# A change to a kernel

A Trainium2 kernel in raw Bass. Each change is traced through the code before it is run; then its result is given, and at the end why.

## The inputs

The reference program's inputs, by name, type and shape:

~~~text
x: float32 [8, 1024, 512]
condB_zX: float32 [8]
condB_zY: float32 [8]
condB_zR: float32 [8]
itok_B_0_2: int32 [8]
itok_B_0_7: int32 [8]
itok_B_0_6: int32 [8]
L1_cond_W1: float32 [512, 128]
L1_cond_b1: float32 [128]
L1_cond_v: float32 [128]
L2_cond_weight: float32 [8, 512, 512]
L2_cond_bias: float32 [8, 512]
L3_cond_down_w: float32 [8, 512, 128]
L3_cond_down_b: float32 [8, 128]
L3_cond_up_w: float32 [8, 128, 512]
L3_cond_up_b: float32 [8, 512]
L3_cond_ln_g: float32 [8, 512]
L3_cond_ln_b: float32 [8, 512]
~~~

## The kernel

This version passes the check below. Parts that the changes do not touch are left out, as marked.

~~~python
from contextlib import ExitStack
import numpy as np
import concourse.bass as bass
from concourse import mybir
F32 = mybir.dt.float32
F32R = mybir.dt.float32r
I32 = mybir.dt.int32
ALU = mybir.AluOpType
ACT = mybir.ActivationFunctionType
AX = mybir.AxisListType
P = 128
BIG = -1.0e30
EPS = 1e-5
TABLE = 4
Z_X, Z_Y, CENTRE, MINUS_R = range(TABLE)
def wait_past(eng, sem, count):
    if isinstance(count, int) and count <= 0:
        return
    eng.wait_ge(sem, count)
class Chain:
    def __init__(self, sem, per_batch):
        self.sem, self.per_batch, self.n = sem, per_batch, 0
# ... lines 23 to 30 left out
def build(nc, x, condB_zX, condB_zY, condB_zR, itok_B_0_2, itok_B_0_7, itok_B_0_6,
          L1_W1, L1_b1, L1_v, L2_w, L2_b, L3_dw, L3_db, L3_uw, L3_ub, L3_g, L3_b, out):
    B, S, D = x.shape
    A = L1_W1.shape[1]
    NJ = S // P
    KD = D // P
# ... lines 37 to 44 left out
    with ExitStack() as ctx:
        def sb(name, shape, dt=F32):
            return ctx.enter_context(nc.sbuf_tensor(name, shape, dt))
        def ps(name, cols):
            return ctx.enter_context(nc.psum_tensor(name, [P, cols], F32))
        def sem(name):
            return ctx.enter_context(nc.semaphore(name))
        ident = sb("ident", [P, P])
        masks = sb("masks", [P, 3, MASK])
        ones = sb("ones", [P, P])
# ... lines 55 to 71 left out
        x2f = sb("x2f", [P, 2, S])
        x1, x1t, x2h, x2l = [], [], [], []
        for q in range(2):
# ... lines 75 to 79 left out
            x2h.append(sb(f"x2h{q}", [P, KD, S], F32R))
        wn_wd = sb("wn_wd", [P, KD + 1, D])
        wn = wn_wd[:, 0:KD, :]
        wd = wn_wd[:, KD, :].rearrange("p (k a) -> p k a", a=P)
# ... lines 84 to 86 left out
        vh = sb("vh", [P, KD, P], F32R)
        vl = sb("vl", [P, KD, P], F32R)
        wu = sb("wu", [P, D])
        wuh = sb("wuh", [P, 2, D], F32R)
        wul = sb("wul", [P, 2, D], F32R)
# ... lines 92 to 97 stand in the diff
        up_row = sb("up_row", [P, D])
        zf = x2f[:, 0, :]
# ... lines 100 to 119 left out
        front_ps = ctx.enter_context(nc.psum_tensor("front_ps", [P, NF, 512], F32))
        pair_a = front_ps[:, 0:2, :].rearrange("p b n -> p (b n)")
        pair_b = front_ps[:, 2:4, :].rearrange("p b n -> p (b n)")
        cbank = front_ps[:, 4, :]
        hidden_ps = (cbank, pair_a[:, 0:512])
        scalars = pair_a[:, 0:3 * B]
        row_ps = [ys[0][:, :], ys[1][:, :], ys[2][:, :], cbank] * 2
        W_PARTS = ((0, 1), (2,), (3,))
        w_ps = (pair_b, cbank, pair_a[:, 0:D])
        w0_ps = (ys[0], ys[1], ys[2], ys[0])
# ... lines 130 to 136 stand in the diff
        NG = len(GROUPS)
        off = [0]
# ... lines 139 to 168 left out
        ones_made = sem("ones_made")
        scalars_ps = sem("scalars_ps")
# ... lines 171 to 176 stand in the diff
        mask_loaded = sem("mask_loaded")
        up_loaded = sem("up_loaded")
# ... lines 179 to 191 left out
        sb_read = sem("sb_read")
# ... lines 193 to 206 left out
        x2h_ready = sem("x2h_ready")
        x2l_ready = sem("x2l_ready")
        wn_ready = sem("wn_ready")
        v_ps = sem("v_ps")
# ... lines 211 to 216 stand in the diff
        banks_cleared = sem("banks_cleared")
        wtl_ready = sem("wtl_ready")
# ... lines 219 to 252 left out
        def blk(j):
            return slice(j * P, (j + 1) * P)
# ... lines 255 to 265 left out
        def _(sp):
# ... lines 267 to 322 left out
            def load_linear(n):
                subject, profile, _ = tokens[n]
# ... lines 325 to 331 stand in the diff
                    "s (k p) -> p (s k)", p=P), allow_slow_non_contiguous=True).then_inc(wt_loaded, 16)
                wait_past(sp, bz_ready, n)
                sp.dma_start(bd_col[:, :], L3_db[bass.ds(profile, 1), :].rearrange("s p -> p s")
                             ).then_inc(wt_loaded, 16)
# ... lines 336 to 350 left out
            def opening():
# ... lines 352 to 359 left out
                load_linear(0)
# ... lines 361 to 368 left out
                load_scale(0)
# ... lines 370 to 379 stand in the diff
                load_next_tokens(2)
# ... lines 381 to 390 stand in the diff
                    load_next_tokens(m + 1)
# ... lines 392 to 395 left out
        def _(pool):
# ... lines 397 to 435 left out
            def add_below(m, c):
                r0, size = c * 2 * P, 2 * P
                pool.wait_ge(above_loaded[c], 16 * ABOVE_DMAS[c] * m)
                def add(dst, lo, hi):
# ... lines 440 to 444 left out
                    pool.dma_start(dst, src, accum_op=ALU.add).then_inc(below_added[c], 16)
# ... lines 446 to 452 left out
            def left_and_right(m, c):
                pool.wait_ge(halo, NC * m + c + 1)
                wait_past(pool, l0_done, NC * m + c - 1)
                pool.tensor_tensor(xd[:, c % 2, :, :], xn[:, c, :, 0:D], xn[:, c, :, 2:D + 2],
                                   ALU.add).then_inc(pool_a, 1)
            def start_sum(n):
                pool.wait_ge(row_loaded, 48 * n + 48)
                row = start_row[:, n % 2, :]
                pool.tensor_tensor(row, row, up_row[:, :], ALU.add).then_inc(start_ready, 1)
            def rest_difference(n):
                pool.wait_ge(row_loaded, 48 * n + 48)
                row = rest_row[:, n % 2, :]
                pool.tensor_tensor(row, row, up_row[:, :], ALU.subtract).then_inc(rest_ready, 1)
# ... lines 466 to 470 left out
            def finish(b, t):
                pool.wait_ge(scaled, NJ * b + t + 1)
                pool.wait_ge(base_stored[t % XB], 16 * (NJ // XB * b + t // XB) + 32)
                pool.dma_start(out[bass.ds(b, 1), blk(t), :].rearrange("b p d -> p (b d)"),
                               o_sb[:, t % OB, :], accum_op=ALU.add).then_inc(stored[t % OB], 16)
            def rest_up(n, q):
                pool.wait_ge(wuh_ready, n + 1)
                pool.tensor_tensor(wul[:, q, :], wu[:, :], wuh[:, q, :].bitcast(F32),
                                   ALU.subtract).then_inc(wul_ready, 1)
            def rest_x2(n, q, k):
                pool.wait_ge(x2h_ready, KD * n + k + 1)
                pool.wait_ge(x2s, NG * (KD * n + k + 1))
                pool.tensor_tensor(x2l[q][:, k, :], x2f[:, k % 2, :], x2h[q][:, k, :].bitcast(F32),
                                   ALU.subtract).then_inc(x2l_ready, 1)
# ... lines 485 to 487 left out
            def first():
# ... lines 489 to 492 left out
                left_and_right(1, 1)
                add_below(1, 2)
                add_below(1, 3)
                left_and_right(1, 2)
                start_sum(0)
# ... lines 498 to 504 stand in the diff
            def steady(b, n, m, q):
                if m is not None:
# ... lines 507 to 513 left out
                rest_up(n, q)
# ... lines 515 to 559 left out
        def _(pe):
            mm = pe.matmul
# ... lines 562 to 580 left out
            def fill(bank):
                pe.wait_ge(edges_clear, 1)
                mm(bank, filler[:, 0:P], filler, start=True, stop=True).then_inc(rows_filled, 1)
# ... lines 584 to 586 left out
            def spread_scalars():
                pe.wait_ge(scalars_in, 16 * SCALAR_DMAS)
                pe.wait_ge(ones_made, 1)
                mm(scalars, ones[0:1, :], raw3[0:1, :, :].rearrange("p q b -> p (q b)"), start=True, stop=True
                   ).then_inc(scalars_ps, 1)
            def sum_sides(t):
                pe.wait_ge(rows_seeded, t + 1)
                if t == 0:
                    pe.wait_ge(sides_made, 1)
                mm(row_ps[t], sides, xn[:, t // 2, t % 2, 1:D + 1], start=False, stop=False, skip_group_check=True)
            def sum_ends(t):
                if t == 0:
                    pe.wait_ge(ends_ready, 1)
                    pe.wait_ge(edges_split, 2)
                mm(row_ps[t], ends[:, t, :], edge_parts, start=False, stop=True, skip_group_check=True
                   ).then_inc(rows_summed, 1)
            def score_hidden(n, q, h):
# ... lines 604 to 610 left out
                for k in range(KD):
                    ins = mm(hidden_ps[h], w1[:, k, :], x1t[q][:, k, half(h)],
                             start=k == 0, stop=k == KD - 1)
                ins.then_inc(h_ps, 1)
            def spread_scores(n, h):
                pe.wait_ge(th_ready, 2 * n + h + 1)
                pe.wait_ge(x1t_ready, NC * n + 3)
                mm(pair_b[:, half(h)], v_col[:, 0:1].to_broadcast([P, P]), th[:, half(h)], start=True, stop=True
                   ).then_inc(sc_ps, 1)
            def scores_by_row(n):
                pe.wait_ge(th_ready, 2 * n + 2)
                for j in range(NJ):
                    ins = mm(SN[:, j:j + 1], th[:, blk(j)], v_col[:, :], start=True, stop=True)
# ... lines 624 to 638 stand in the diff
                pe.wait_ge(ex_ready, n + 1)
                mm(ZG, ones[:, :], E_ROW, start=True, stop=True).then_inc(g_ps, 1)
            def transpose_w(n, part):
                if part == 0:
                    pe.wait_ge(x2s, KD * NG * (n + 1))
                for hb in W_PARTS[part]:
                    if hb == 3:
                        pe.wait_ge(zf_ready, 4 * n + 4)
                    for ob in range(KD):
                        ins = pe.transpose(w_ps[part][:, (hb - W_PARTS[part][0]) * D + ob * P:
                                                      (hb - W_PARTS[part][0]) * D + (ob + 1) * P],
                                           wn[:, ob, blk(hb)], ident[:, :])
                ins.then_inc(wt_ps, 1)
            def transpose_first_w(hb):
                pe.wait_ge(wn_ready, 1)
                pe.wait_ge(rows_taken, NJ)
                if hb == 3:
                    pe.wait_ge(wtl_ready, 1)
                for ob in range(KD):
                    ins = pe.transpose(w0_ps[hb][:, blk(ob)], wn[:, ob, blk(hb)], ident[:, :])
                ins.then_inc(wt_ps, 1)
            def clear_banks():
                pe.wait_ge(wtl_ready, 4)
                for t in range(YB):
                    ins = mm(ys[t][:, :], ends[0:1, 3, :], zh[0:1, 0:D], start=True, stop=True)
# ... lines 664 to 677 stand in the diff
            def pool_blocks(n, q, k, groups):
                for g in groups:
# ... lines 680 to 689 left out
                    for j in range(j0, j1):
                        o = (j - j0) * (P + 1)
                        ins = mm(front_ps[:, GROUP_BANK[k % 2][g], o:o + P + 1], x1[q][:, k, j, :],
                                 pt[:, j, :], start=True, stop=True)
                if g == NG - 1:
                    ins.then_inc(p_mm, 1)
# ... lines 696 to 702 stand in the diff
                        ins = split_product(pair_a[:, half(h)], (
                            (vh[:, k, :], x2h[q][:, k, half(h)]), (vl[:, k, :], x2h[q][:, k, half(h)]),
                            (vh[:, k, :], x2l[q][:, k, half(h)])), k == 0, k == KD - 1)
                    if k == KD - 1:
                        ins.then_inc(z_ps, 1)
            def linear(b, q, t):
                y = bank(b, t)
                pe.wait_ge(y_seeded, NJ * b + t + 1)
                for k in range(KD):
                    if t == 0 and (k != 1 or b == 0):
                        pe.wait_ge(wtl_ready, w_parts(b) + ((1, 1, 2, 3) if b else (1, 2, 3, 4))[k])
                    ins = split_product(y[:, :], (
                        (x2h[q][:, k, blk(t)], wth[:, k, :]), (x2h[q][:, k, blk(t)], wtl[:, k, :]),
                        (x2l[q][:, k, blk(t)], wth[:, k, :])), False, k == KD - 1)
                ins.then_inc(y_ps, 1)
            def adapter_up(b, q, t):
# ... lines 719 to 724 left out
                ins = split_product(y[:, :], (
                    (zh[:, blk(t)], wuh[:, q, :]), (zh[:, blk(t)], wul[:, q, :]),
                    (zl[:, blk(t)], wuh[:, q, :])), False, True)
                ins.then_inc(u_ps, 1)
            def opening():
                fill(ys[0][:, :])
                keep_warm()
                spread_scalars()
                fill(ys[1][:, :])
                fill(ys[2][:, :])
                fill(cbank)
                sum_sides(0)
                keep_warm()
                sum_sides(1)
                sum_ends(0)
                sum_sides(2)
                sum_ends(1)
                sum_sides(3)
                sum_ends(2)
                sum_ends(3)
                transpose_x1(0, 0, 0)
                sum_sides(4)
                sum_ends(4)
                transpose_x1(0, 0, 1)
                sum_sides(5)
                sum_ends(5)
                sum_sides(6)
                sum_ends(6)
                sum_sides(7)
                sum_ends(7)
# ... lines 755 to 758 left out
                spread_scores(0, 0)
                spread_scores(0, 1)
                transpose_first_w(0)
                transpose_first_w(1)
                scores_by_row(0)
                transpose_first_w(2)
                block_sums(0)
                down_through_w(0)
# ... lines 767 to 774 stand in the diff
                pool_blocks(0, 0, 1, (0, 1))
                pool_blocks(0, 0, 1, (2,))
                pool_blocks(0, 0, 2, (0, 1))
                pool_blocks(0, 0, 2, (2,))
                pool_blocks(0, 0, 3, (0, 1))
                pool_blocks(0, 0, 3, (2,))
                clear_banks()
                adapter_down(0, 0)
                linear(0, 0, 0)
                transpose_x1(1, 1, 0)
                transpose_x1(1, 1, 1)
                linear(0, 0, 1)
# ... lines 787 to 794 left out
                scores_by_row(1)
                linear(0, 0, 2)
                block_sums(1)
                down_through_w(1)
                adapter_up(0, 0, 2)
                linear(0, 0, 3)
                transpose_p(1, 0)
            def steady(b, n, m, q):
                transpose_alpha(n)
                transpose_p(n, 1)
# ... lines 805 to 810 left out
                linear(b, 1 - q, 4)
# ... lines 812 to 814 left out
                linear(b, 1 - q, 5)
# ... lines 816 to 863 left out
        def _(act):
            def copy(dst, src):
                return act.activation(dst, src, ACT.Identity)
            def reflect(m, c):
                act.wait_ge(x_loaded[c], 16 * m + 16)
                copy(xn[:, c, :, 0:D + 2:D + 1], xn[:, c, :, 2:D:D - 3]).then_inc(halo, 1)
            def scale_rows(m, c):
                act.wait_ge(below_added[c], 16 * BELOW_DMAS[c] * m)
                act.activation(xu[:, c, :, :], xu[:, c, :, :], ACT.Identity,
                               scale=scalar(Z_Y, m)).then_inc(scaled_rows, 1)
# ... lines 874 to 882 left out
            def scale_edges():
# ... lines 884 to 886 left out
                act.activation(edges_y, edges, ACT.Identity, scale=zy).then_inc(edges_scaled, 1)
                act.activation(edge_parts[0:EDGE, :], edges, ACT.Identity, scale=zy).then_inc(edges_split, 1)
# ... lines 889 to 892 left out
            def seed_rows(c):
# ... lines 894 to 897 left out
                for j in range(2):
                    act.activation(row_ps[2 * c + j], xd[:, c % 2, j, :], ACT.Identity,
                                   scale=scalar(Z_X, 0)).then_inc(rows_seeded, 1)
            def centre(m, c):
                act.wait_ge(around, NC * (m - 1) + c + 1)
                act.activation(xd[:, c % 2, :, :], xn[:, c, :, 1:D + 1], ACT.Identity,
                               bias=scalar(CENTRE, m), scale=scalar(MINUS_R, m)
                               ).then_inc(c_done, 1)
# ... lines 906 to 911 left out
            def hidden(n, h):
                wait_past(act, p_mm, KD * n)
                act.wait_ge(h_ps, 2 * n + h + 1)
                act.activation(th[:, half(h)], hidden_ps[h], ACT.Tanh,
                               bias=b1_col[:, 0:1]).then_inc(th_ready, 1)
# ... lines 917 to 920 left out
            def row_exps(n):
                act.wait_ge(negm_ready, n + 1)
                for j in range(NJ):
                    ins = act.activation(pn[:, blk(j)], pn[:, blk(j)], ACT.Exp, bias=NEGM[:, j:j + 1],
                                         accum_out=ZD[:, j:j + 1])
                ins.then_inc(p_exp, 1)
# ... lines 927 to 933 stand in the diff
                act.wait_ge(wt_ps, w_parts(n) + part + 1)
                wait_past(act, y_ps, NJ * n)
                copy(wth[:, lo:hi, :], w_ps[part].rearrange("p (k q) -> p k q", k=hi - lo)
                     ).then_inc(wth_ready, 1)
            def round_first_w(hb):
                act.wait_ge(wt_ps, hb + 1)
                copy(wth[:, hb, :], w0_ps[hb][:, :]).then_inc(wth_ready, 1)
            def round_up(n, q):
                act.wait_ge(up_loaded, 16 * n + 16)
                wait_past(act, y_free, NJ * (n - 1))
                copy(wuh[:, q, :], wu[:, :]).then_inc(wuh_ready, 1)
# ... lines 945 to 950 left out
            def keep_alpha(n):
                act.wait_ge(al_ps, n + 1)
                wait_past(act, x2s, KD * NG * n)
                copy(alb[:, :], pair_b[:, :]).then_inc(alb_ready, 1)
            def round_x2(n, q, k):
                act.wait_ge(x2s, NG * (KD * n + k + 1))
                copy(x2h[q][:, k, :], x2f[:, k % 2, :]).then_inc(x2h_ready, 1)
            def adapter_relu(n, h):
                act.wait_ge(bz_ready, n + 1)
                act.wait_ge(z_ps, 2 * n + h + 1)
                wait_past(act, u_ps, NJ * n - NJ // 2 + h * (NJ // 2))
                act.activation(zf[:, half(h)], pair_a[:, half(h)], ACT.Relu,
                               bias=bz[:, 0:1]).then_inc(zf_ready, 1)
                act.activation(zh[:, half(h)], pair_a[:, half(h)], ACT.Relu,
                               bias=bz[:, 0:1]).then_inc(zf_ready, 1)
            def seed(b, t):
                act.wait_ge(start_ready, b + 1)
                if NJ * b + t < YB:
                    act.wait_ge(banks_cleared, 1)
                else:
                    act.wait_ge(y_free, NJ * b + t - YB + 1)
                copy(bank(b, t)[:, :], start_row[:, b % 2, :]).then_inc(y_seeded, 1)
            def scale(b, t):
                o = o_sb[:, t % OB, :]
                act.wait_ge(rstd_ready, NJ * b + t + 1)
                act.wait_ge(y_free, NJ * b + t + 1)
                act.activation(o, o, ACT.Identity, scale=rstd[:, t % OB:t % OB + 1]).then_inc(scaled, 1)
            def store_base(b, t):
                act.wait_ge(x3_ready, NJ * b + t + 1)
                act.dma_start(out[bass.ds(b, 1), blk(t), :].rearrange("b p d -> p (b d)"),
                              x3[:, t % XB, :]).then_inc(base_stored[t % XB], 16)
            def store_last(t):
                act.wait_ge(last_sum, t - FIRST_LAST + 1)
                act.dma_start(out[LAST:LAST + 1, blk(t), :].rearrange("b p d -> p (b d)"),
                              o_sb[:, t % OB, :]).then_inc(last_stored[t % OB], 16)
            def opening():
                load_scalars()
                load_edges()
                reflect(0, 0)
                square(0)
                square(1)
                seed_rows(0)
                reflect(0, 1)
                scale_edges()
                reflect(0, 2)
                seed_rows(1)
                seed_rows(2)
                reflect(0, 3)
                square(2)
                seed_rows(3)
                square(3)
                keep_x1t(0, 0, 0)
# ... lines 1003 to 1005 left out
                hidden(0, 0)
                hidden(0, 1)
# ... lines 1008 to 1010 left out
                round_first_w(2)
            def first():
                reflect(1, 0)
                reflect(1, 1)
                small_exps(0)
                row_exps(0)
                scale_rows(1, 0)
                round_v(0)
                scale_rows(1, 1)
                reflect(1, 2)
                centre(1, 0)
                keep_p(0, 0)
                keep_p(0, 1)
                keep_alpha(0)
                round_first_w(3)
                round_x2(0, 0, 0)
                round_x2(0, 0, 1)
                round_x2(0, 0, 2)
                round_x2(0, 0, 3)
                scale_rows(1, 2)
                centre(1, 1)
                reflect(1, 3)
                seed(0, 0)
                seed(0, 1)
                adapter_relu(0, 0)
                scale_rows(1, 3)
                adapter_relu(0, 1)
                seed(0, 2)
                centre(1, 2)
                keep_x1t(1, 1, 0)
                keep_x1t(1, 1, 1)
                centre(1, 3)
                round_up(1, 1)
                keep_x1t(1, 1, 2)
                keep_x1t(1, 1, 3)
                store_base(0, 1)
                hidden(1, 0)
                scale(0, 0)
                seed(0, 3)
                hidden(1, 1)
                store_base(0, 0)
            def steady(b, n, m, q):
                if m is not None:
                    reflect(m, 0)
                small_exps(n)
                if m is not None:
                    reflect(m, 1)
                row_exps(n)
                round_v(n)
                keep_p(n, 0)
                store_base(b, 2)
                keep_alpha(n)
                keep_p(n, 1)
                seed(b, 4)
                scale(b, 1)
                if m is not None:
                    reflect(m, 2)
# ... lines 1068 to 1141 left out
        def _(dve):
# ... lines 1143 to 1146 left out
            def clear_tiles():
                dve.memset(filler, 0.0).then_inc(edges_clear, 1)
                dve.memset(edges, 0.0).then_inc(edges_clear, 1)
                dve.memset(ones[:, :], 1.0).then_inc(ones_made, 1)
                dve.memset(ends_f, 0.0).then_inc(edges_clear, 1)
                dve.wait_ge(strip_made, 1)
                dve.tensor_tensor(beside, strip[:, 0:P], strip[:, 2:P + 2],
                                  ALU.add).then_inc(beside_made, 1)
            def write_table():
# ... lines 1156 to 1164 left out
                centre = table[:, CENTRE, :]
# ... lines 1166 to 1168 left out
                dve.tensor_tensor(centre, centre, zr, ALU.add).then_inc(table_made, 1)
                dve.wait_ge(table_made, 1)
            def make_sides():
                dve.wait_ge(beside_made, 1)
                dve.tensor_scalar(beside, beside, scalar(Z_Y, 0), None, ALU.mult).then_inc(beside_made, 1)
                dve.wait_ge(beside_made, 2)
                dve.scalar_tensor_tensor(out=sides, in0=strip[:, 1:P + 1], scalar=scalar(CENTRE, 0),
                                         in1=beside, op0=ALU.mult, op1=ALU.add).then_inc(sides_made, 1)
            def make_ends():
                dve.wait_ge(ends_made, 1)
                dve.tensor_copy(ends, ends_f).then_inc(ends_ready, 1)
            def split_edges():
                dve.wait_ge(edges_scaled, 1)
                dve.wait_ge(edges_split, 1)
                dve.tensor_tensor(edge_parts[EDGE:2 * EDGE, :], edges_y, edge_parts[0:EDGE, :].bitcast(F32),
                                  ALU.subtract).then_inc(edges_split, 1)
            def add_sides(c):
                dve.wait_ge(halo, c + 1)
                wait_past(dve, rows_seeded, 2 * c - 2)
                dve.tensor_tensor(xd[:, c % 2, :, :], xn[:, c, :, 0:D], xn[:, c, :, 2:D + 2],
                                  ALU.add).then_inc(sides_added, 1)
            def add_around(m, c):
                dve.wait_ge(scaled_rows, NC * (m - 1) + c + 1)
                dve.wait_ge(pool_a, NC * (m - 1) + c + 1)
                dve.scalar_tensor_tensor(out=xu[:, c, :, :], in0=xd[:, c % 2, :, :], scalar=scalar(Z_X, m),
                                         in1=xu[:, c, :, :], op0=ALU.mult, op1=ALU.add
                                         ).then_inc(around, 1)
# ... lines 1196 to 1206 left out
            def times_x(m, c):
                dve.wait_ge(c_done, NC * (m - 1) + c + 1)
                dve.tensor_tensor(xd[:, c % 2, :, :], xd[:, c % 2, :, :], xn[:, c, :, 1:D + 1],
                                  ALU.mult).then_inc(own_done, 1)
            def diffuse(m, q, c):
                dve.wait_ge(own_done, NC * (m - 1) + c + 1)
                wait_past(dve, y_ps, NJ * (m - 2) + 2 * c + 2)
                dve.tensor_tensor(x1[q][:, :, 2 * c:2 * c + 2, :].rearrange("p k j i -> p j k i"),
                                  xd[:, c % 2, :, :].rearrange("p j (k i) -> p j k i", i=P),
                                  xu[:, c, :, :].rearrange("p j (k i) -> p j k i", i=P),
                                  ALU.add).then_inc(l0_done, 1)
# ... lines 1218 to 1226 stand in the diff
                wait_past(dve, pt_ps, 2 * n)
                spread = pair_b[:, half(h)].rearrange("p (j l) -> p j l", l=P)
# ... lines 1229 to 1232 left out
                front.mark(dve.tensor_tensor(pn[:, half(h)].rearrange("p (j l) -> p j l", l=P),
                                             spread, own_mask, ALU.add))
                dve.tensor_reduce(MI[:, 4 * h:4 * h + 4], spread, AX.X, ALU.max).then_inc(sb_read, 1)
            def maxima(n):
# ... lines 1237 to 1239 left out
                dve.wait_ge(sb_read, 2 * n + 2)
                mi_all = MI.rearrange("p (o i) -> p o i", o=1).to_broadcast([P, NJ, NJ])
                front.mark(dve.tensor_tensor(by_j(KM), by_j(mask[:, P:P + NB]), mi_all, ALU.add))
# ... lines 1243 to 1245 left out
                front.mark(dve.tensor_tensor(ARG[:, 0:NJ], SN, MI, ALU.subtract))
# ... lines 1247 to 1249 left out
                front.mark(dve.tensor_tensor(by_j(ARG[:, NJ:NJ + NB]), by_j(KM), mcar_all, ALU.subtract))
                front.wait(dve, n)
                wait_past(dve, p_exp, n)
                dve.tensor_scalar(NEGM, M, -1.0, None, ALU.mult).then_inc(negm_ready, 1)
# ... lines 1254 to 1260 stand in the diff
                dve.wait_ge(ex_ready, n + 1)
                front.mark(dve.tensor_tensor(prod[:, 0, :, :], ZG.rearrange("p (o i) -> p o i", o=1
                                             ).to_broadcast([P, NJ, NJ]), by_j(KAP), ALU.mult))
                front.wait(dve, n)
                dve.tensor_reduce(CC[:, 0:NJ], prod[:, 0, :, :], AX.X, ALU.add).then_inc(cc_ready, 1)
            def row_weights(n):
                dve.wait_ge(cc_ready, n + 1)
                front.mark(dve.tensor_tensor(ZT, ALH, CC[:, 0:NJ], ALU.mult))
                dve.wait_ge(p_exp, n + 1)
                front.wait(dve, n)
                front.mark(dve.tensor_tensor(ZT2, ZT, ZD, ALU.add))
                front.wait(dve, n)
                front.mark(dve.tensor_tensor(ZT, ZT2, mask[:, P + NB:MASK], ALU.mult))
# ... lines 1274 to 1277 left out
                dve.tensor_tensor(AL, ALH, RZ, ALU.mult).then_inc(al_ready, 1)
            def probabilities(n, h):
                for j in range(4 * h, 4 * h + 4):
                    ins = dve.scalar_tensor_tensor(out=pn[:, blk(j)], in0=pn[:, blk(j)],
                                                   scalar=RZ[:, j:j + 1], in1=ident[:, :],
# ... lines 1283 to 1291 stand in the diff
                dve.tensor_tensor(wtl[:, lo:hi, :], w_ps[part].rearrange("p (k q) -> p k q", k=hi - lo),
                                  wth[:, lo:hi, :].bitcast(F32), ALU.subtract).then_inc(wtl_ready, 1)
            def rest_first_w(hb):
                dve.wait_ge(wth_ready, hb + 1)
                dve.tensor_tensor(wtl[:, hb, :], w0_ps[hb][:, :], wth[:, hb, :].bitcast(F32),
                                  ALU.subtract).then_inc(wtl_ready, 1)
            def carry_products(n, k):
                dve.wait_ge(p_mm, KD * n + k + 1)
                for g, (j0, j1) in enumerate(GROUPS):
                    sums = front_ps[:, GROUP_BANK[k % 2][g], 0:(j1 - j0) * (P + 1)].rearrange(
                        "p (o i c) -> p o i c", o=1, c=P + 1)[:, :, :, P]
                    ins = dve.tensor_tensor(prod[:, k % 2, :, j0:j1], sums.to_broadcast([P, NJ, j1 - j0]),
                                            by_j(KAP)[:, :, j0:j1], ALU.mult)
                ins.then_inc(products_made, 1)
            def carry(k):
                return CC[:, (k + 1) * NJ:(k + 2) * NJ]
            def carry_sums(n, k):
                dve.wait_ge(products_made, KD * n + k + 1)
                dve.tensor_reduce(carry(k), prod[:, k % 2, :, :], AX.X, ALU.add).then_inc(carry_made, 1)
            def add_carry(n, k, g):
                if g == GROUP_ORDER[0]:
                    wait_past(dve, x2h_ready, KD * n + k - 1)
                    wait_past(dve, x2l_ready, KD * n + k - 1)
# ... lines 1315 to 1319 left out
                for j in range(j0, j1):
                    o = (j - j0) * (P + 1)
                    ins = dve.scalar_tensor_tensor(
# ... lines 1323 to 1328 stand in the diff
                                  ALU.subtract).then_inc(zl_ready, 1)
            def moments(b, t):
# ... lines 1331 to 1343 left out
                dve.tensor_scalar(ve[:, r:r + 1], mv[:, r, 1:2], EPS, None, ALU.add).then_inc(ve_ready, 1)
            def subtract_mean(b, q, t):
                dve.wait_ge(g_loaded[b % 2], 16 * (b // 2) + 16)
                dve.scalar_tensor_tensor(out=o_sb[:, t % OB, :], in0=bank(b, t)[:, :],
                                         scalar=mv[:, t % OB, 0:1], in1=g_row[:, q, :],
                                         op0=ALU.subtract, op1=ALU.mult).then_inc(y_free, 1)
            def keep_x3(b, t):
                dve.wait_ge(rest_ready, b + 1)
                dve.wait_ge(y_ps, NJ * b + t + 1)
                if b == LAST and t - XB >= FIRST_LAST:
                    dve.wait_ge(last_sum, t - XB - FIRST_LAST + 1)
                else:
                    dve.wait_ge(base_stored[t % XB], 16 * (NJ // XB * b + t // XB) + 16)
                dve.tensor_tensor(x3[:, t % XB, :], bank(b, t)[:, :], rest_row[:, b % 2, :],
                                  ALU.add).then_inc(x3_ready, 1)
            def sum_last(t):
# ... lines 1360 to 1362 left out
                o = o_sb[:, t % OB, :]
                dve.scalar_tensor_tensor(out=o, in0=o, scalar=rstd[:, t % OB:t % OB + 1], in1=x3[:, t % XB, :],
                                         op0=ALU.mult, op1=ALU.add).then_inc(last_sum, 1)
            def opening():
                write_table()
                add_sides(0)
                make_ends()
                make_sides()
                add_sides(1)
                split_edges()
                add_sides(2)
                first_diffuse(0, 0)
                first_diffuse(0, 1)
                add_sides(3)
# ... lines 1377 to 1382 stand in the diff
                maxima(0)
                rest_first_w(0)
                block_weights(0)
                rest_first_w(1)
# ... lines 1387 to 1399 stand in the diff
                add_carry(0, 0, 0)
                add_carry(0, 0, 1)
                carry_products(0, 1)
                carry_sums(0, 1)
                add_carry(0, 1, 2)
                add_carry(0, 1, 0)
# ... lines 1406 to 1412 stand in the diff
                carry_products(0, 3)
                carry_sums(0, 3)
# ... lines 1415 to 1420 stand in the diff
                keep_x3(0, 0)
                add_around(1, 3)
                times_x(1, 2)
                diffuse(1, 1, 2)
                rest_z(0, 0)
                keep_x3(0, 1)
                times_x(1, 3)
                diffuse(1, 1, 3)
                rest_z(0, 1)
# ... lines 1430 to 1435 stand in the diff
                maxima(n)
                moments(b, 1)
                block_weights(n)
                subtract_mean(b, 1 - q, 1)
                keep_x3(b, 2)
                row_weights(n)
                adapter_bias(n)
                rest_v(n)
                probabilities(n, 0)
                probabilities(n, 1)
                keep_x3(b, 3)
# ... lines 1447 to 1499 left out
                if m is not None:
                    times_x(m, 2)
                    add_around(m, 3)
                    diffuse(m, 1 - q, 2)
                keep_x3(n, 0)
                if m is not None:
                    times_x(m, 3)
                    diffuse(m, 1 - q, 3)
                rest_z(n, 0)
                keep_x3(n, 1)
                moments(n, 0)
# ... lines 1511 to 1516 stand in the diff
                    mask_scores(m, 1)
            def last():
                moments(LAST, 1)
                subtract_mean(LAST, 1, 1)
                keep_x3(LAST, 2)
                keep_x3(LAST, 3)
# ... lines 1523 to 1525 left out
                keep_x3(LAST, 4)
# ... lines 1527 to 1564 left out
~~~

## The check

Each version is built for the chip and then run in the instruction-level simulator with its race detector on. The run must end, and the outputs must be finite and agree with the reference within bounds. A version can fail by a data race, a semaphore race, a deadlock, NaN or inf, wrong values, a read of memory that it has not written, or a refusal by the build. The simulator fills memory that was never written with NaN and refuses most reads of bytes that still belong to an earlier tile.

## Change 1, to the kernel above

~~~diff
--- before.py
+++ after.py
@@ -92,6 +92,7 @@
         b_col = sb("b_col", [P, KD])
         bd_col = sb("bd_col", [P, 1])
         bz = sb("bz", [P, 1])
+        down_b = sb("down_b", [P, P])
         g_row = sb("g_row", [P, 2, D])
         start_row = sb("start_row", [P, 2, D])
         rest_row = sb("rest_row", [P, 2, D])
@@ -130,7 +131,10 @@
         def w_parts(n):
             return 3 * n + (1 if n else 0)
         SN, ZG = cbank[:, 0:NJ], cbank[:, NJ:2 * NJ]
-        BZ = pair_a[:, 512:513]
+        def v_bank(n):
+            return (pair_a if n else pair_b)[:, 0:KD * P]
+        def bz_bank(n):
+            return (pair_a if n else pair_b)[:, 512:513]
         GROUPS = ((0, 3), (3, 6), (6, 8))
         GROUP_BANK = ((0, 1, 2), (3, 4, 2))
         GROUP_ORDER = (2, 0, 1)
@@ -171,6 +175,7 @@
         products_made = sem("products_made")
         carry_made = sem("carry_made")
         wt_loaded = sem("wt_loaded")
+        wn_loaded = sem("wn_loaded")
         row_loaded = sem("row_loaded")
         start_ready = sem("start_ready")
         rest_ready = sem("rest_ready")
@@ -211,6 +216,7 @@
         vh_ready = sem("vh_ready")
         vl_ready = sem("vl_ready")
         bz_ps = sem("bz_ps")
+        down_b_made = sem("down_b_made")
         bz_ready = sem("bz_ready")
         wt_ps = sem("wt_ps")
         wth_ready = sem("wth_ready")
@@ -325,7 +331,7 @@
                 wait_past(sp, wt_ps, w_parts(n))
                 wait_past(sp, bz_ps, n)
                 sp.dma_start(wn, L2_w[bass.ds(subject, 1), :, :].rearrange(
-                    "s (k p) h -> p (s k) h", p=P)).then_inc(wt_loaded, 16)
+                    "s (k p) h -> p (s k) h", p=P)).then_inc(wn_loaded, 16)
                 sp.dma_start(wd, L3_dw[bass.ds(profile, 1), :, :].rearrange(
                     "s (k p) h -> p (s k) h", p=P)).then_inc(wt_loaded, 16)
                 sp.dma_start(b_col[:, :], L2_b[bass.ds(subject, 1), :].rearrange(
@@ -370,10 +376,10 @@
                 load_tokens(1)
             def first():
                 load_rows(1)
+                load_linear(1)
                 load_scale(1)
                 load_next(1, 0)
                 load_mask(1)
-                load_linear(1)
                 load_next(1, 1)
                 load_next(1, 2)
                 load_next(1, 3)
@@ -381,10 +387,10 @@
             def steady(b, n, m, q):
                 if m is not None:
                     load_rows(m)
+                    load_linear(m)
                     load_scale(m)
                     load_next(m, 0)
                     load_mask(m)
-                    load_linear(m)
                     load_next(m, 1)
                     load_next(m, 2)
                     load_next(m, 3)
@@ -498,7 +504,6 @@
                 rest_x2(0, 0, 0)
                 rest_x2(0, 0, 1)
                 rest_x2(0, 0, 2)
-                rest_x2(0, 0, 3)
                 rest_up(0, 0)
                 left_and_right(1, 3)
                 root(0, 0)
@@ -624,15 +629,17 @@
                 ins.then_inc(sn_ps, 1)
             def down_through_w(n):
                 pe.wait_ge(wn_ready, n + 1)
+                pe.wait_ge(wt_loaded, 48 * n + 48)
                 pe.wait_ge(th_ready, 2 * n + 2)
+                if n == 0:
+                    pe.wait_ge(sb_read, 2)
                 for hb in range(KD):
                     for ob in range(KD):
-                        ins = mm(pair_a[:, blk(hb)], wn[:, ob, blk(hb)], wd[:, ob, :],
+                        ins = mm(v_bank(n)[:, blk(hb)], wn[:, ob, blk(hb)], wd[:, ob, :],
                                  start=ob == 0, stop=ob == KD - 1)
                 ins.then_inc(v_ps, 1)
-                for ob in range(KD):
-                    ins = mm(BZ, wd[:, ob, :], b_col[:, ob:ob + 1], start=ob == 0, stop=ob == KD - 1)
-                ins.then_inc(bz_ps, 1)
+                pe.wait_ge(down_b_made, KD * n + KD)
+                mm(bz_bank(n), down_b[:, :], ones[:, 0:1], start=True, stop=True).then_inc(bz_ps, 1)
             def block_sums(n):
                 if n == 0:
                     pe.wait_ge(const_made, CONST_MADE)
@@ -664,14 +671,18 @@
                 ins.then_inc(banks_cleared, 1)
             def transpose_p(n, h):
                 pe.wait_ge(pn_ready, 2 * n + h + 1)
-                pe.wait_ge(vl_ready, n + 1)
-                pe.wait_ge(bz_ready, n + 1)
+                if n:
+                    pe.wait_ge(vl_ready, n + 1)
+                    pe.wait_ge(bz_ready, n + 1)
                 for j in range(4 * h, 4 * h + 4):
                     ins = pe.transpose(pair_a[:, blk(j)], pn[:, blk(j)], ident[:, :])
                 ins.then_inc(pt_ps, 1)
             def transpose_alpha(n):
                 pe.wait_ge(al_ready, n + 1)
                 pe.wait_ge(sb_read, 2 * n + 2)
+                if n == 0:
+                    pe.wait_ge(vl_ready, 1)
+                    pe.wait_ge(bz_ready, 1)
                 for j in range(NJ):
                     ins = pe.transpose(pair_b[:, blk(j)], AL[:, j:j + 1].to_broadcast([P, P]), ident[:, :])
                 ins.then_inc(al_ps, 1)
@@ -696,7 +707,7 @@
             def adapter_down(n, q):
                 pe.wait_ge(x2s, KD * NG * n + 3 * NG)
                 pe.wait_ge(vl_ready, n + 1)
-                for h, ks in ((0, (0, 1, 2)), (1, (0, 1, 2)), (0, (3,)), (1, (3,))):
+                for h, ks in ((0, (0, 1)), (1, (0, 1)), (0, (2,)), (1, (2,)), (0, (3,)), (1, (3,))):
                     for k in ks:
                         if h == 0:
                             pe.wait_ge(x2l_ready, KD * n + k + 1)
@@ -767,8 +778,8 @@
                 transpose_first_w(3)
                 transpose_p(0, 0)
             def first():
+                transpose_p(0, 1)
                 transpose_alpha(0)
-                transpose_p(0, 1)
                 pool_blocks(0, 0, 0, (0,))
                 pool_blocks(0, 0, 0, (1,))
                 pool_blocks(0, 0, 0, (2,))
@@ -927,7 +938,7 @@
             def round_v(n):
                 act.wait_ge(v_ps, n + 1)
                 wait_past(act, z_ps, 2 * n)
-                copy(vh[:, :, :], pair_a[:, 0:KD * P].rearrange("p (k q) -> p k q", k=KD)
+                copy(vh[:, :, :], v_bank(n).rearrange("p (k q) -> p k q", k=KD)
                      ).then_inc(vh_ready, 1)
             def round_w(n, part):
                 lo, hi = W_PARTS[part][0], W_PARTS[part][-1] + 1
@@ -1218,9 +1229,17 @@
             def add_identity(n):
                 if n == 0:
                     dve.wait_ge(const_made, 1)
-                dve.wait_ge(wt_loaded, 64 * n + 64)
+                dve.wait_ge(wn_loaded, 16 * n + 16)
                 ident_all = ident[:, :].rearrange("p (o h) -> p o h", o=1).to_broadcast([P, KD, P])
                 dve.tensor_tensor(w_diagonal, w_diagonal, ident_all, ALU.add).then_inc(wn_ready, 1)
+            def weigh_down(n):
+                dve.wait_ge(wt_loaded, 48 * n + 48)
+                wait_past(dve, bz_ps, n)
+                dve.tensor_scalar(down_b[:, :], wd[:, 0, :], b_col[:, 0:1], None, ALU.mult).then_inc(down_b_made, 1)
+                for ob in range(1, KD):
+                    dve.wait_ge(down_b_made, KD * n + ob)
+                    dve.scalar_tensor_tensor(out=down_b[:, :], in0=wd[:, ob, :], scalar=b_col[:, ob:ob + 1],
+                                             in1=down_b[:, :], op0=ALU.mult, op1=ALU.add).then_inc(down_b_made, 1)
             def mask_scores(n, h):
                 if h == 0:
                     dve.wait_ge(mask_loaded, 16 * n + 16)
@@ -1254,7 +1273,7 @@
                 dve.tensor_tensor(ARG[:, NJ + NB:], MCAR, M, ALU.subtract).then_inc(arg_ready, 1)
             def rest_v(n):
                 dve.wait_ge(vh_ready, n + 1)
-                dve.tensor_tensor(vl[:, :, :], pair_a[:, 0:KD * P].rearrange("p (k q) -> p k q", k=KD),
+                dve.tensor_tensor(vl[:, :, :], v_bank(n).rearrange("p (k q) -> p k q", k=KD),
                                   vh[:, :, :].bitcast(F32), ALU.subtract).then_inc(vl_ready, 1)
             def block_weights(n):
                 dve.wait_ge(g_ps, n + 1)
@@ -1283,9 +1302,10 @@
                                                    op0=ALU.mult, op1=ALU.add)
                 ins.then_inc(pn_ready, 1)
             def adapter_bias(n):
+                dve.wait_ge(wt_loaded, 48 * n + 48)
                 dve.wait_ge(bz_ps, n + 1)
                 wait_past(dve, zf_ready, 4 * n)
-                dve.tensor_tensor(bz[:, :], BZ, bd_col[:, :], ALU.add).then_inc(bz_ready, 1)
+                dve.tensor_tensor(bz[:, :], bz_bank(n), bd_col[:, :], ALU.add).then_inc(bz_ready, 1)
             def rest_w(n, part):
                 lo, hi = W_PARTS[part][0], W_PARTS[part][-1] + 1
                 dve.wait_ge(wth_ready, w_parts(n) + part + 1)
@@ -1323,6 +1343,11 @@
                         out=x2f[:, k % 2, blk(j)], in0=alb[:, blk(j)], scalar=carry(k)[:, j:j + 1],
                         in1=front_ps[:, GROUP_BANK[k % 2][g], o:o + P], op0=ALU.mult, op1=ALU.add)
                 ins.then_inc(x2s, 1)
+            def last_first_rest_x2():
+                dve.wait_ge(x2h_ready, KD)
+                dve.wait_ge(x2l_ready, KD - 1)
+                dve.tensor_tensor(x2l[0][:, KD - 1, :], x2f[:, (KD - 1) % 2, :],
+                                  x2h[0][:, KD - 1, :].bitcast(F32), ALU.subtract).then_inc(x2l_ready, 1)
             def rest_z(n, h):
                 dve.wait_ge(zf_ready, 4 * n + 2 * h + 2)
                 dve.tensor_tensor(zl[:, half(h)], zf[:, half(h)], zh[:, half(h)].bitcast(F32),
@@ -1377,6 +1402,7 @@
                 first_diffuse(0, 2)
                 first_diffuse(0, 3)
                 add_identity(0)
+                weigh_down(0)
                 mask_scores(0, 0)
                 mask_scores(0, 1)
             def first():
@@ -1387,13 +1413,10 @@
                 rest_first_w(2)
                 row_weights(0)
                 probabilities(0, 0)
+                probabilities(0, 1)
                 rest_v(0)
                 adapter_bias(0)
-                add_around(1, 0)
-                probabilities(0, 1)
-                add_around(1, 1)
-                times_x(1, 0)
-                diffuse(1, 1, 0)
+                rest_first_w(3)
                 carry_products(0, 0)
                 carry_sums(0, 0)
                 add_carry(0, 0, 2)
@@ -1406,7 +1429,6 @@
                 add_carry(0, 1, 1)
                 carry_products(0, 2)
                 carry_sums(0, 2)
-                rest_first_w(3)
                 add_carry(0, 2, 2)
                 add_carry(0, 2, 0)
                 add_carry(0, 2, 1)
@@ -1415,6 +1437,11 @@
                 add_carry(0, 3, 2)
                 add_carry(0, 3, 0)
                 add_carry(0, 3, 1)
+                last_first_rest_x2()
+                add_around(1, 0)
+                times_x(1, 0)
+                diffuse(1, 1, 0)
+                add_around(1, 1)
                 times_x(1, 1)
                 diffuse(1, 1, 1)
                 add_around(1, 2)
@@ -1430,6 +1457,7 @@
                 moments(0, 0)
                 subtract_mean(0, 0, 0)
                 add_identity(1)
+                weigh_down(1)
                 mask_scores(1, 0)
                 mask_scores(1, 1)
             def steady(b, n, m, q):
@@ -1511,6 +1539,7 @@
                 subtract_mean(n, q, 0)
                 if m is not None:
                     add_identity(m)
+                    weigh_down(m)
                 rest_z(n, 1)
                 if m is not None:
                     mask_scores(m, 0)
~~~

### Trace

1. The diff, in order.
 - Adds SBUF tile `down_b` [128,128] F32 (512 bytes per partition).
 - Replaces `BZ` by `v_bank(n)` and `bz_bank(n)`: `pair_b` (banks 2, 3) for n=0, `pair_a` (banks 0, 1) otherwise.
 - Adds semaphores `wn_loaded` and `down_b_made`. The `wn` DMA now counts on `wn_loaded`; `wt_loaded` keeps three DMAs.
 - Moves SP `load_linear` ahead of `load_scale` and `load_next(.,0)`.
 - Removes Pool `rest_x2(0,0,3)`; DVE gains `last_first_rest_x2`.
 - PE: new waits in `down_through_w`, one bias matmul from `down_b`, changed waits in `transpose_p` and `transpose_alpha`, new k order in `adapter_down`, `transpose_p(0,1)` before `transpose_alpha(0)`.
 - ACT: only the source of `round_v` changes.
 - DVE: `add_identity` waits on `wn_loaded`; `weigh_down` is new; in `first`, `probabilities(0,1)` and `rest_first_w(3)` move up, while `add_around(1,0)`, `add_around(1,1)`, `times_x(1,0)` and `diffuse(1,1,0)` move down past all carries.

2. Load counts. `wd`, `b_col` and `bd_col` each add 16 to `wt_loaded`, so 48 per batch matches `48 * n + 48`. `wn` adds 16, matching `16 * n + 16`. Each wait is for the full total of its batch, and the next batch's loads start only after `wait_past(sp, bz_ps, n)`.

3. Is `wd` or `b_col` overwritten while `weigh_down` reads it? The reload waits for `bz_ps` n. The matmul behind that increment waits for `down_b_made` `KD*n + KD`, which is the last DVE read, and the v matmuls over `wd` come earlier on PE, where the Trainium skill says matmuls complete in program order. Those lines close it. `down_b` itself is rewritten only after `wait_past(dve, bz_ps, n)`.

4. `weigh_down` chain: KD is 4, given the four first-W blocks. `tensor_scalar` brings `down_b_made` to 1; ob=1,2,3 wait for 1,2,3 and leave 4. Each read-after-write on DVE has its semaphore. The operands are SBUF F32 with [P,1] scalars, which is legal. The sum is down_b[p,a] = sum over ob of wd*b_col; multiplying by a column of `ones` sums over p, which is the old bias product.

5. PSUM for n=0: v goes to bank 2 and bz to bank 3. Those banks held the spread scores, read by `mask_scores(0,h)`; `pe.wait_ge(sb_read, 2)` orders the overwrite. `transpose_alpha(0)` overwrites `pair_b` after `vl_ready` 1 and `bz_ready` 1, so the new readers are finished. `transpose_p(0,0)` writes bank 0, last printed as the `hidden(0,1)` source; `pn_ready` 1 descends from `th_ready` through the scores, so that read is over as well.

6. SP order. `load_linear(1)` holds the queue until `bz_ready` 1. Does anything before `adapter_bias(0)` need `load_next(1,0)`? The body of `load_next` is left out, so no verdict rests on it.

7. DVE moves against ACT order. Does any engine wait for the moved `add_around(1,0)` before DVE can reach it? The one printed increment of `around` is in `add_around`. Its reader on ACT is `centre(m, c)`: `act.wait_ge(around, NC * (m - 1) + c + 1)`. For m=1, c=0 the count is 1, the first `add_around`.

8. ACT `first()` has no changed lines. It runs `reflect(1,0)`, `reflect(1,1)`, `small_exps(0)`, `row_exps(0)`, `scale_rows(1,0)`, `round_v(0)`, `scale_rows(1,1)`, `reflect(1,2)`, `centre(1,0)`, `keep_p(0,0)`, `keep_p(0,1)`, `keep_alpha(0)`, `round_first_w(3)`, `round_x2(0,0,0)`. The Trainium skill gives the ScalarE queue as strict FIFO, so nothing after `centre(1,0)` passes it.

9. DVE `first()` after the change: `row_weights(0)`, `probabilities(0,0)`, `probabilities(0,1)`, `rest_v(0)`, `adapter_bias(0)`, `rest_first_w(3)`, then four carry rounds, `last_first_rest_x2()`, and only then `add_around(1,0)`. `rest_v(0)` needs `vh_ready` 1 from `round_v(0)`, which stands before `centre(1,0)` on ACT and can run.

10. `rest_first_w(3)` waits with `dve.wait_ge(wth_ready, hb + 1)`, value 4. Three come from the first rounds; the fourth is `round_first_w(3)` on ACT, behind `centre(1,0)`. So DVE stands at `wth_ready` 4 with `around` at 0, and ACT stands at `around` 1 with `wth_ready` at 3. DVE is strict FIFO too, so `add_around(1,0)` cannot go ahead.

11. Could another source lift either count? By the old order, `add_around(1,0)` itself had to be what brings `around` to 1, its numbering starting at NC*0+0+1. `wth_ready` gets its fourth count from block 3, in program order on ACT. No schedule breaks the cycle.

12. Even without `rest_first_w(3)` the carries would hang. `carry_products(0,0)` waits for `p_mm` 1, whose matmuls read `pt`, which comes from `keep_p(0,0)` and `keep_p(0,1)`, also behind `centre(1,0)`. In the old DVE order `add_around(1,0)` came before `probabilities(0,1)` and the first carry, so this cycle was absent.

13. Remaining places. `last_first_rest_x2` waits for `x2h_ready` 4, itself past the stuck point; `x2l_ready` 3 keeps its increments in order. The regrouped `adapter_down` keeps start at k=0 and stop at k=3 for each half.

14. Ranking: the counts and bank reuse traced hold. The ACT–DVE cycle, `centre(1,0)` on `around` against `rest_first_w(3)` on `wth_ready`, is certain on every schedule and arises in the first batch, before any output is complete. The forecast is a deadlock.

Verdict before the run: it deadlocks (chance of passing: 3 in 100).

### Result

The version deadlocked.

~~~text
DeadlockException: Deadlock detected!
simulate(): machine quiescent with 48 timeline(s) still parked — deadlock:
  core 0 I-1717: parked on SemWait { wait: SyncWait { sync_type: semaphore, id: 155, ant_name: Some("pt_ready"), wait_mode: sem_ge_imm, wait_value: Some(1), wait_reg: None }, receive_overhead_ns: 29 }
  core 0 I-184: parked on SemWait { wait: SyncWait { sync_type: semaphore, id: 126, ant_name: Some("start_ready"), wait_mode: sem_ge_imm, wait_value: Some(1), wait_reg: None }, receive_overhead_ns: 0 }
  core 0 I-4496: parked on SemWait { wait: SyncWait { sync_type: semaphore, id: 134, ant_name: Some("around"), wait_mode: sem_ge_imm, wait_value: Some(1), wait_reg: None }, receive_overhead_ns: 8 }
[cut]
~~~

## Trying a fix

Step 10 found it: `around` at 1 is ACT's `centre(1, 0)`, and `pt_ready` at 1 is PE starved behind it. `start_ready` at 1 is likely SP in `load_rows(1)`, behind Pool's `left_and_right(1, 2)`, whose `l0_done` count of 5 needs the moved `diffuse(1, 1, 0)`.

~~~diff
--- before.py
+++ after.py
@@ -1417,4 +1417,7 @@
                 rest_v(0)
                 adapter_bias(0)
+                add_around(1, 0)
+                times_x(1, 0)
+                diffuse(1, 1, 0)
                 rest_first_w(3)
                 carry_products(0, 0)
@@ -1439,7 +1442,4 @@
                 add_carry(0, 3, 1)
                 last_first_rest_x2()
-                add_around(1, 0)
-                times_x(1, 0)
-                diffuse(1, 1, 0)
                 add_around(1, 1)
                 times_x(1, 1)
~~~

`add_around(1, 0)` frees ACT before `rest_first_w(3)` needs it, and `diffuse(1, 1, 0)` frees Pool for `start_sum(0)` and the three `rest_x2` calls that `last_first_rest_x2` counts. Moving only `add_around` would leave that second cycle. Chunk 1 stays after the carries; its Pool follower `left_and_right(1, 3)` stands behind `rest_x2`. Counts and space are unchanged. The main risk is a hidden fault in the left-out lines, such as the earlier `load_linear`. Chance of passing: 85 in 100.

The patched version passed the check.

The run confirms that the patched order ends and passes the check; the patched version was not run on a chip. The patch cures the fault. It gives up the part of the change that put chunk 0's `add_around`, `times_x` and `diffuse` after the carries. The try stated as fact that `pt_ready` comes from behind `centre(1, 0)` and that `diffuse(1, 1, 0)` brings `l0_done` to 5; both are likely, and rest on left-out bodies. No run tested the three calls one by one.

## Why change 1 failed

The rule, from the Trainium skill's TensorE page, is that ACT and DVE are strict FIFO: a wait that cannot be met holds all that stands behind it. The counts come from the code.

Before the change, `add_around(1, 0)` stood ahead of `probabilities(0, 1)`, and `diffuse(1, 1, 0)` ahead of the first carry, so DVE gave `around` 1 and, likely, `l0_done` 5 before it waited on work behind their readers.

A chip would therefore hang on the same waits (not run).

The trace in hindsight. The forecast was right, and step 10 decided it. The result bears out steps 7 to 11 on ACT's side: an `around` wait of 1 never ends. The printed part of the message does not show DVE's wait for `wth_ready` 4; that half is read from the code. Step 12 names another wait that the same block would starve, through `keep_p`; it leans on left-out bodies. Step 6 stayed open on the left-out `load_next`, and the passing run shows that the moved `load_linear(1)` does not deadlock once `diffuse(1, 1, 0)` is early. The trace did not follow Pool, where `left_and_right(1, 2)` stands ahead of `start_sum(0)` and of the `rest_x2` calls that the carries wait for. That is a likely second cycle, which no run showed alone.

To carry over. When a call on one in-order engine queue is moved later past waits, list each semaphore it increments, find who waits on it, and check that no wait now ahead of the call needs something queued behind that waiter; include third engines such as Pool here.
